# A change to a kernel

A Trainium2 kernel in raw Bass. Each change is traced through the code before it is run; then its result is given, and at the end why.

## The inputs

From the reference program:

~~~python
kernel_name = 'mk_conv_seq_d1_conv_nchw128_aab832'
_drawn_inputs = setup_inputs
def setup_inputs(seed: int = 0):
    np.random.seed(seed)
    _w = jnp.asarray
    def _rec_inputs():
        import jax
        import jax.numpy as jnp
        _gk = jax.random.key(seed)
        x = -0.0002928 + 1 * jax.random.normal(jax.random.fold_in(_gk, 1), (8, 128, 64, 64), jnp.float32)
        return x
    x = _rec_inputs()
    def _L0_conv_setup():
        import math
        import jax, jax.numpy as jnp
        import numpy as np
        def _unfold(x, kh, kw, dh, dw, ph, pw):
            n, c, h, w = x.shape
            xp = jnp.pad(x, ((0, 0), (0, 0), (ph, ph), (pw, pw)))
            patches = jnp.stack([xp[:, :, i * dh:i * dh + h, j * dw:j * dw + w] for i in range(kh) for j in range(kw)], axis=2)
            return patches
        key = jax.random.key(seed)
        k1, k2, k3, k4 = jax.random.split(key, 4)
        n, c, h, w = (8, 128, 64, 64)
        x = jax.random.normal(k1, (n, c, h, w), dtype=jnp.float32)
        p1_w = 0.1 * jax.random.normal(k2, (1, c, h, 1), dtype=jnp.float32)
        p7_w = jax.random.normal(k3, (c, c), dtype=jnp.float32) / np.sqrt(c)
        p10_w = jax.random.normal(k4, (c * 21, c // 4), dtype=jnp.float32) / np.sqrt(c // 4)
        return {'x': x, 'p1_w': p1_w, 'p7_w': p7_w, 'p10_w': p10_w}
    _L0_conv_all = _L0_conv_setup()
    _L0_conv_in = {k: v for k, v in _L0_conv_all.items() if k in ('p1_w', 'p7_w', 'p10_w', )}
    del _L0_conv_all
    return {
        "x": x,
        "L0_conv_p1_w": _L0_conv_in["p1_w"],
        "L0_conv_p7_w": _L0_conv_in["p7_w"],
        "L0_conv_p10_w": _L0_conv_in["p10_w"],
    }
def setup_inputs(seed=0):
    import zlib
    import numpy as np
    out = dict(_drawn_inputs(seed))
    spreads = {}
    factors = {}
    for name, (base, spread) in spreads.items():
        noise = np.random.default_rng([zlib.crc32(name.encode()), seed]).standard_normal(out[name].shape)
        drawn = base * np.exp(spread * noise) if base else spread * noise
        out[name] = jnp.asarray(drawn.astype(out[name].dtype))
    for name, factor in factors.items():
        out[name] = (out[name] * factor).astype(out[name].dtype)
    return out
~~~

## The kernel

This version passes the check below. Lines that stand in the diff are not repeated here, as marked.

~~~python
from contextlib import ExitStack
import concourse.bass as bass
from concourse import mybir
P = 128
N_IMG, C, H, W = 8, 128, 64, 64
GROUPS = 4
CG = C // GROUPS
KH, KW = 3, 7
TAPS = KH * KW
PIX = H * W
HALF = 512
QUARTER = 2 * HALF
ROWS_F = 16
PHASES = 4
# ... lines 15 to 22 stand in the diff
SCALE = 1.0 / ((H * W) ** 0.5 * (C * TAPS) ** 0.5)
FIFTH = -1.0 / 5.0
LAST = N_IMG - 1
UNITS = N_IMG * GROUPS
SMALL = 16 * 3
# ... lines 28 to 36 stand in the diff
        def bank(name):
            return ctx.enter_context(nc.psum_tensor(name, [P, HALF], F32))
        def sem(name):
# ... lines 40 to 46 stand in the diff
        relu_pad = sb("relu_pad", [P, 2, ROWS_F, RB_W])
        pair_sum = sb("pair_sum", [P, ROWS_F, PS_W])
        box = sb("box", [P, 2, QUARTER])
        base = sb("base", [P, 8, HALF])
        t2 = sb("t2", [P, 8, HALF])
        t1T = sb("t1T", [P, 2, BLOCKS, C])
        yT = sb("yT", [P, 2, BLOCKS, C])
        p1T_sb = sb("p1T_sb", [P, 2, C])
# ... lines 55 to 74 stand in the diff
        pq_done = sem("pq_done")
        q_copied = sem("q_copied")
        seeded = sem("seeded")
        m_done = sem("m_done")
        y_turned = sem("y_turned")
        t1_ready = sem("t1_ready")
        a_done = sem("a_done")
# ... lines 82 to 87 stand in the diff
        t13_done = sem("t13_done")
        out_ready = sem("out_ready")
        stored = [sem(f"stored{h}") for h in range(8)]
        U_STEPS = 3
        BOX_STEPS = 3
        def wait(eng, s, value):
            if value > 0:
                eng.wait_ge(s, value)
        block = ctx.enter_context(nc.Block())
# ... lines 97 to 109 stand in the diff
                sp.dma_start(xn[:, f, :], x_nat[n, :, f, :]).then_inc(xn_loaded[f], 16)
            def load_pixels(n):
                wait(sp, a_done, n)
                for q in range(4):
                    e, j = q // 2, 8 * (q % 2)
                    sp.dma_start(t1T[:, e, j:j + 8, :], x_pix[n, :, e, j:j + 8, :]).then_inc(xp_loaded[q], 16)
            def store(n, h):
                if n < 0:
                    return
                sp.wait_ge(out_ready, 8 * n + h + 1)
                sp.dma_start(out[n, :, h * HALF:(h + 1) * HALF], base[:, h, :]).then_inc(stored[h], 16)
            load_weights(0)
            load_group(0)
            load_weights(1)
            load_group(1)
            load_weights(2)
            load_weights(3)
            sp.dma_start(p1_sb[:], p1).then_inc(small_loaded, 16)
            sp.dma_start(p7_sb[:], p7T).then_inc(small_loaded, 16)
            sp.dma_start(p1T_sb[:], p1T).then_inc(small_loaded, 16)
# ... lines 130 to 153 stand in the diff
                sp.wait_ge(stored[h], 16 * N_IMG)
        @block.gpsimd
        def _(pool):
            def t1_part(n, q):
                e, j = q // 4, 4 * (q % 4)
                pool.wait_ge(xp_loaded[q // 2], 16 * (n + 1))
                part = t1T[:, e, j:j + 4, :]
                nc.gpsimd.tensor_tensor(part, part, p1T_sb[:, e, :].unsqueeze(1).broadcast_to([P, 4, C]),
                                        ALU.mult).then_inc(t1_ready, 1)
            def t2_half(n, h):
                f = h // 2
                pool.wait_ge(xn_loaded[f], 16 * (n + 1))
                wait(pool, t13_done, 8 * (n - 1) + h + 1)
                x_half = xn[:, f, (h % 2) * HALF:(h % 2 + 1) * HALF].rearrange("p (a b) -> p a b", b=W)
                factor = p1_plus[:, 8 * h:8 * h + 8].unsqueeze(2).broadcast_to([P, 8, W])
                nc.gpsimd.tensor_tensor(t2[:, h, :].rearrange("p (a b) -> p a b", b=W), x_half, factor,
                                        ALU.mult).then_inc(t2_ready, 1)
            pool.wait_ge(small_loaded, SMALL)
            nc.gpsimd.tensor_scalar_add(p1_plus[:], p1_sb[:], 1.0).then_inc(p1_plus_ready, 1)
            pool.wait_ge(p1_plus_ready, 1)
            for n in range(N_IMG):
                for q in range(8):
                    t1_part(n, q)
                for h in range(8):
                    t2_half(n, h)
        @block.scalar
        def _(act):
            def copy(dst, src, scale=1.0):
                return nc.scalar.activation(dst, src, ACT.Copy, scale=scale)
            def half_weights(g):
                act.wait_ge(w_loaded[g], 16)
# ... lines 185 to 221 stand in the diff
            def weights(g):
                dve.wait_ge(w_loaded[g], 16)
                step = U_STEPS * g
                nc.vector.tensor_tensor(u_sum[:, g % 2, :], u_planes[:, g, U_0, :], u_planes[:, g, U_3, :],
                                        ALU.add).then_inc(u_steps, 1)
                dve.wait_ge(half_ready, g + 1)
                dve.wait_ge(u_steps, step + 1)
                nc.vector.scalar_tensor_tensor(
                    out=u_planes[:, g, U_1, :], in0=u_sum[:, g % 2, :], scalar=0.5, in1=u_planes[:, g, U_2, :],
                    op0=ALU.mult, op1=ALU.add).then_inc(u_steps, 1)
                dve.wait_ge(u_steps, step + 2)
# ... lines 233 to 266 stand in the diff
                n, g = u // GROUPS, u % GROUPS
# ... lines 268 to 300 stand in the diff
                dve.wait_ge(t13_done, 8 * n + h + 1)
                dve.wait_ge(base_ready, 8 * n + h + 1)
                nc.vector.tensor_tensor(base[:, h, :], at[:], base[:, h, :], ALU.max).then_inc(out_ready, 1)
# ... lines 304 to 402 stand in the diff
                for t in range(2 * BLOCKS):
                    e, j = t // BLOCKS, t % BLOCKS
                    last = nc.tensor.matmul(ps_t13[:, 0:P], yT[:, e, j, :], t1T[:, e, j, :],
                                            start=(t == 0), stop=(t == 2 * BLOCKS - 1))
                last.then_inc(a_done, 1)
            def p7_half(n, h):
                if n < 0:
# ... lines 410 to 419 stand in the diff
                pe.wait_ge(aT_ready, n + 1)
                pe.wait_ge(t2_ready, 8 * n + h + 1)
# ... lines 422 to 474 stand in the diff
    from concourse.bass_utils import run_bass_kernel_spmd
    x = np.asarray(inputs["x"])
    p1 = np.asarray(inputs["L0_conv_p1_w"])
    p7 = np.asarray(inputs["L0_conv_p7_w"])
    p10 = np.asarray(inputs["L0_conv_p10_w"])
# ... lines 480 to 487 stand in the diff
        "x_pix": x_pix,
        "x_conv": x_conv,
# ... lines 490 to 496 stand in the diff
    out = nc.dram_tensor("out", (N_IMG, C, PIX), F32, kind="ExternalOutput").ap()
    conv_seq_kernel(nc, *args, out)
    result = run_bass_kernel_spmd(nc, [arrays], core_ids=[0]).results[0]["out"]
    return np.ascontiguousarray(result).reshape(N_IMG, C, H, W)
~~~

## The check

Each version is built for the chip and then run in the instruction-level simulator with its race detector on. The run must end, and the outputs must be finite and agree with the reference within bounds. A version can fail by a data race, a semaphore race, a deadlock, NaN or inf, wrong values, a read of memory that it has not written, or a refusal by the build. The simulator fills memory that was never written with NaN and refuses most reads of bytes that still belong to an earlier tile.

## Change 1, to the kernel above

~~~diff
--- before.py
+++ after.py
@@ -15,8 +15,9 @@
 BLOCKS = 16
 BLOCKS_PAD = 18
 PAIRS = 32
-JW = 3
-WCOLS = JW * P
+TILE = 64
+WCOLS = 4 * TILE
+SETS = 3
 RB_W = W + 12
 PS_W = W + 6
 LO = 6
@@ -28,9 +29,9 @@
 F32 = mybir.dt.float32
 ALU = mybir.AluOpType
 ACT = mybir.ActivationFunctionType
+U_0, U_2, U_3, U_1 = range(4)
 V_0, V_2, V_1, V_3 = range(4)
-U_0, U_2, U_3, U_1 = range(4)
-def conv_seq_kernel(nc, x_nat, x_pix, x_conv, p1, p1T, p7T, w_toep, out):
+def conv_seq_kernel(nc, x_nat, x_pix, x_conv, p1, p1T, p7T, w_tiles, out):
     with ExitStack() as ctx:
         def sb(name, shape):
             return ctx.enter_context(nc.sbuf_tensor(name, shape, F32))
@@ -40,7 +41,7 @@
             return ctx.enter_context(nc.semaphore(name))
         u_planes = sb("u_planes", [P, GROUPS, 4, WCOLS])
         u_sum = sb("u_sum", [P, 2, WCOLS])
-        xw = sb("xw", [P, 2, 2, BLOCKS_PAD, PAIRS + 1])
+        xw = sb("xw", [P, 3, 2, BLOCKS_PAD, PAIRS + 1])
         v_planes = sb("v_planes", [P, 3, 4, BLOCKS_PAD, PAIRS])
         q_sb = sb("q_sb", [P, HALF])
         xn = sb("xn", [P, 4, QUARTER])
@@ -55,20 +56,24 @@
         p1_sb = sb("p1_sb", [P, H])
         p1_plus = sb("p1_plus", [P, H])
         p7_sb = sb("p7_sb", [P, P])
+        p7_fifth = sb("p7_fifth", [P, P])
         aT = sb("aT", [P, 2, P])
-        ps_one = bank("ps_one")
-        ps_two = bank("ps_two")
-        ps_y = [[bank(f"ps_y{b}{e}") for e in range(2)] for b in range(2)]
+        ps_y = [[bank(f"ps_y{s}{e}") for e in range(2)] for s in range(SETS)]
         ps_p7 = bank("ps_p7")
         ps_t13 = bank("ps_t13")
-        tail_banks = [ps_t13, ps_p7, ps_one, ps_two, ps_y[0][0], ps_y[0][1], ps_y[1][0], ps_y[1][1]]
+        tail_banks = [ps_t13, ps_y[0][0], ps_y[0][1], ps_y[1][0], ps_y[1][1], ps_y[2][0], ps_y[2][1], ps_p7]
+        tail_p7_banks = {4: ps_y[2][0], 5: ps_y[2][1], 6: ps_y[0][0], 7: ps_y[0][1]}
+        def p7_bank(n, h):
+            return tail_p7_banks.get(h, ps_p7) if n == LAST else ps_p7
         w_loaded = [sem(f"w_loaded{g}") for g in range(GROUPS)]
         small_loaded = sem("small_loaded")
-        xw_loaded = [sem(f"xw_loaded{b}") for b in range(2)]
+        xw_loaded = [sem(f"xw_loaded{b}") for b in range(3)]
         xn_loaded = [sem(f"xn_loaded{f}") for f in range(4)]
         xp_loaded = [sem(f"xp_loaded{q}") for q in range(4)]
         zeroed = sem("zeroed")
         p1_plus_ready = sem("p1_plus_ready")
+        p7_scaled = sem("p7_scaled")
+        p7_bank_set = sem("p7_bank_set")
         half_ready = sem("half_ready")
         u_steps = sem("u_steps")
         v_ready = sem("v_ready")
@@ -82,6 +87,7 @@
         aT_ready = sem("aT_ready")
         relu_ready = sem("relu_ready")
         box_steps = sem("box_steps")
+        x_seeded = sem("x_seeded")
         p7_done = sem("p7_done")
         base_ready = sem("base_ready")
         t2_ready = sem("t2_ready")
@@ -97,13 +103,12 @@
         @block.sync
         def _(sp):
             def load_weights(g):
-                sp.dma_start(u_planes[:, g, 0:3, :], w_toep[g]).then_inc(w_loaded[g], 16)
+                sp.dma_start(u_planes[:, g, 0:3, :], w_tiles[g]).then_inc(w_loaded[g], 16)
             def load_group(u):
                 if u >= UNITS:
                     return
-                wait(sp, v_ready, 3 * (u - 2) + 3)
-                n, g = u // GROUPS, u % GROUPS
-                sp.dma_start(xw[:, u % 2], x_conv[n, g]).then_inc(xw_loaded[u % 2], 16)
+                wait(sp, v_ready, 3 * (u - 3) + 3)
+                sp.dma_start(xw[:, u % 3], x_conv[u // GROUPS, u % GROUPS]).then_inc(xw_loaded[u % 3], 16)
             def load_natural(n, f):
                 wait(sp, t2_ready, 8 * (n - 1) + 2 * f + 2)
                 wait(sp, base_ready, 8 * (n - 1) + 2 * f + 2)
@@ -130,24 +135,25 @@
             load_group(2)
             for n in range(N_IMG):
                 u = GROUPS * n
+                load_group(u + 3)
+                load_natural(n, 0)
+                store(n - 2, 5)
+                load_natural(n, 1)
                 store(n - 2, 6)
-                load_group(u + 3)
+                load_group(u + 4)
                 store(n - 2, 7)
-                load_natural(n, 0)
-                load_natural(n, 1)
-                load_group(u + 4)
+                load_natural(n, 2)
                 load_pixels(n)
-                load_natural(n, 2)
+                load_group(u + 5)
                 store(n - 1, 0)
+                store(n - 1, 1)
                 load_natural(n, 3)
-                store(n - 1, 1)
-                load_group(u + 5)
-                for h in range(2, 5):
-                    store(n - 1, h)
+                store(n - 1, 2)
                 load_group(u + 6)
-                store(n - 1, 5)
-            store(LAST - 1, 6)
-            store(LAST - 1, 7)
+                store(n - 1, 3)
+                store(n - 1, 4)
+            for h in range(5, 8):
+                store(LAST - 1, h)
             for h in range(8):
                 store(LAST, h)
             for h in range(8):
@@ -185,37 +191,80 @@
                 copy(u_planes[:, g, U_2, :], u_planes[:, g, U_2, :], 0.5).then_inc(half_ready, 1)
             def copy_two(u):
                 act.wait_ge(pq_done, u + 1)
-                copy(q_sb[:], ps_two[:]).then_inc(q_copied, 1)
+                wait(act, seeded, 2 * u)
+                copy(q_sb[:], ps_y[u % SETS][1][:]).then_inc(q_copied, 1)
             def relu(n, f):
+                if n < 0:
+                    return
                 i = 4 * n + f
                 act.wait_ge(xn_loaded[f], 16 * (n + 1))
                 wait(act, box_steps, BOX_STEPS * (i - 1))
                 nc.scalar.activation(relu_pad[:, i % 2, :, LO:LO + W],
                                      xn[:, f, :].rearrange("p (a b) -> p a b", b=W),
                                      ACT.Relu).then_inc(relu_ready, 1)
+            def seed_x(n, h):
+                if n < 0:
+                    return
+                i = 8 * n + h
+                act.wait_ge(xn_loaded[h // 2], 16 * (n + 1))
+                act.wait_ge(p7_bank_set, 1)
+                wait(act, base_ready, i)
+                if n == LAST and h >= 4:
+                    act.wait_ge(y_turned, 2 * (UNITS - 1))
+                copy(p7_bank(n, h)[:], xn[:, h // 2, (h % 2) * HALF:(h % 2 + 1) * HALF]).then_inc(x_seeded, 1)
+            def base_half(n, h):
+                if n < 0:
+                    return
+                act.wait_ge(p7_done, 8 * n + h + 1)
+                wait(act, stored[h], 16 * n)
+                copy(base[:, h, :], p7_bank(n, h)[:]).then_inc(base_ready, 1)
             def turn_a(n):
+                if n < 0:
+                    return
                 act.wait_ge(a_done, n + 1)
                 copy(aT[:, n % 2, :], ps_t13[:, 0:P], SCALE).then_inc(aT_ready, 1)
             half_weights(0)
             half_weights(1)
+            act.wait_ge(small_loaded, SMALL)
+            copy(p7_fifth[:], p7_sb[:], FIFTH).then_inc(p7_scaled, 1)
             for n in range(N_IMG):
                 u = GROUPS * n
+                relu(n - 1, 3)
+                base_half(n - 1, 2)
+                seed_x(n - 1, 3)
                 copy_two(u)
+                base_half(n - 1, 3)
+                seed_x(n - 1, 4)
                 if n == 0:
                     half_weights(2)
-                if n:
-                    relu(n - 1, 3)
+                relu(n, 0)
+                base_half(n - 1, 4)
+                seed_x(n - 1, 5)
                 copy_two(u + 1)
+                base_half(n - 1, 5)
+                seed_x(n - 1, 6)
+                turn_a(n - 1)
                 if n == 0:
                     half_weights(3)
-                relu(n, 0)
-                if n:
-                    turn_a(n - 1)
+                relu(n, 1)
+                base_half(n - 1, 6)
+                seed_x(n - 1, 7)
                 copy_two(u + 2)
-                relu(n, 1)
+                base_half(n - 1, 7)
+                seed_x(n, 0)
+                relu(n, 2)
+                base_half(n, 0)
+                seed_x(n, 1)
                 copy_two(u + 3)
-                relu(n, 2)
+                base_half(n, 1)
+                seed_x(n, 2)
             relu(LAST, 3)
+            base_half(LAST, 2)
+            seed_x(LAST, 3)
+            base_half(LAST, 3)
+            for h in range(4, 8):
+                seed_x(LAST, h)
+                base_half(LAST, h)
             turn_a(LAST)
         @block.vector
         def _(dve):
@@ -233,34 +282,26 @@
                 nc.vector.scalar_tensor_tensor(
                     out=u_planes[:, g, U_2, :], in0=u_sum[:, g % 2, :], scalar=0.5, in1=u_planes[:, g, U_2, :],
                     op0=ALU.mult, op1=ALU.subtract).then_inc(u_steps, 1)
-            def planes_low(u):
+            def planes(u):
                 if u >= UNITS:
                     return
-                b = u % 2
-                dve.wait_ge(xw_loaded[b], 16 * (u // 2 + 1))
+                b = u % 3
+                dve.wait_ge(xw_loaded[b], 16 * (u // 3 + 1))
                 wait(dve, m_done, u - 2)
                 second = xw[:, b, 0, :, 1:PAIRS + 1].unsqueeze(1).broadcast_to([P, 2, BLOCKS_PAD, PAIRS])
-                nc.vector.tensor_tensor(v_planes[:, u % 3, V_0:V_2 + 1], xw[:, b, :, :, 0:PAIRS], second,
+                nc.vector.tensor_tensor(v_planes[:, b, V_0:V_2 + 1], xw[:, b, :, :, 0:PAIRS], second,
                                         ALU.subtract).then_inc(v_ready, 1)
-            def plane_one(u):
-                if u >= UNITS:
-                    return
-                b = u % 2
-                nc.vector.tensor_tensor(v_planes[:, u % 3, V_1], xw[:, b, 1, :, 0:PAIRS],
-                                        xw[:, b, 0, :, 1:PAIRS + 1], ALU.add).then_inc(v_ready, 1)
-            def plane_three(u):
-                if u >= UNITS:
-                    return
-                b = u % 2
-                nc.vector.tensor_tensor(v_planes[:, u % 3, V_3], xw[:, b, 1, :, 1:PAIRS + 1],
-                                        xw[:, b, 1, :, 0:PAIRS], ALU.subtract).then_inc(v_ready, 1)
+                nc.vector.tensor_tensor(v_planes[:, b, V_1], xw[:, b, 1, :, 0:PAIRS], xw[:, b, 0, :, 1:PAIRS + 1],
+                                        ALU.add).then_inc(v_ready, 1)
+                nc.vector.tensor_tensor(v_planes[:, b, V_3], xw[:, b, 1, :, 1:PAIRS + 1], xw[:, b, 1, :, 0:PAIRS],
+                                        ALU.subtract).then_inc(v_ready, 1)
             def seeds(u):
-                b = u % 2
+                one, two = ps_y[u % SETS]
                 dve.wait_ge(pq_done, u + 1)
                 dve.wait_ge(q_copied, u + 1)
-                wait(dve, y_turned, 2 * (u - 2) + 2)
-                nc.vector.tensor_tensor(ps_y[b][0][:], ps_one[:], q_sb[:], ALU.subtract).then_inc(seeded, 1)
-                nc.vector.tensor_tensor(ps_y[b][1][:], ps_one[:], q_sb[:], ALU.add).then_inc(seeded, 1)
+                nc.vector.tensor_tensor(two[:], one[:], q_sb[:], ALU.add).then_inc(seeded, 1)
+                dve.wait_ge(seeded, 2 * u + 1)
+                nc.vector.tensor_tensor(one[:], one[:], q_sb[:], ALU.subtract).then_inc(seeded, 1)
             def turn_y(u):
                 if u < 0:
                     return
@@ -268,33 +309,27 @@
                 dve.wait_ge(m_done, u + 1)
                 wait(dve, a_done, n)
                 for e in range(2):
-                    nc.vector.transpose(yT[:, e, :, CG * g:CG * (g + 1)], ps_y[u % 2][e][:].rearrange(
+                    nc.vector.transpose(yT[:, e, :, CG * g:CG * (g + 1)], ps_y[u % SETS][e][:].rearrange(
                         "p (j r) -> p j r", r=PAIRS)).then_inc(y_turned, 1)
-            def box_sums(n, f):
+            def box_two(n, f):
                 if n < 0:
                     return
                 i = 4 * n + f
-                step = BOX_STEPS * i
                 dve.wait_ge(relu_ready, i + 1)
                 wait(dve, p7_done, 2 * i - 2)
                 r = relu_pad[:, i % 2]
-                dst = box[:, f % 2, :].rearrange("p (a b) -> p a b", b=W)
                 nc.vector.tensor_tensor(pair_sum[:], r[:, :, 0:PS_W], r[:, :, 3:3 + PS_W],
                                         ALU.add).then_inc(box_steps, 1)
-                dve.wait_ge(box_steps, step + 1)
-                nc.vector.tensor_tensor(dst, pair_sum[:, :, 0:W], pair_sum[:, :, 6:6 + W],
-                                        ALU.add).then_inc(box_steps, 1)
-                dve.wait_ge(box_steps, step + 2)
-                nc.vector.tensor_tensor(dst, dst, r[:, :, 12:12 + W], ALU.add).then_inc(box_steps, 1)
-            def base_half(n, h):
-                if n < 0:
-                    return
-                dve.wait_ge(p7_done, 8 * n + h + 1)
-                wait(dve, stored[h], 16 * n)
-                nc.vector.scalar_tensor_tensor(
-                    out=base[:, h, :], in0=ps_p7[:], scalar=FIFTH,
-                    in1=xn[:, h // 2, (h % 2) * HALF:(h % 2 + 1) * HALF],
-                    op0=ALU.mult, op1=ALU.add).then_inc(base_ready, 1)
+                dve.wait_ge(box_steps, BOX_STEPS * i + 1)
+                nc.vector.tensor_tensor(box[:, f % 2, :].rearrange("p (a b) -> p a b", b=W), pair_sum[:, :, 0:W],
+                                        pair_sum[:, :, 6:6 + W], ALU.add).then_inc(box_steps, 1)
+            def box_last(n, f):
+                if n < 0:
+                    return
+                i = 4 * n + f
+                dst = box[:, f % 2, :].rearrange("p (a b) -> p a b", b=W)
+                dve.wait_ge(box_steps, BOX_STEPS * i + 2)
+                nc.vector.tensor_tensor(dst, dst, relu_pad[:, i % 2, :, 12:12 + W], ALU.add).then_inc(box_steps, 1)
             def max_half(n, h, at=ps_t13):
                 if n < 0:
                     return
@@ -304,99 +339,111 @@
             nc.vector.memset(relu_pad[:, 1], 0.0).then_inc(zeroed, 1)
             nc.vector.memset(relu_pad[:, 0], 0.0).then_inc(zeroed, 1)
             weights(0)
-            planes_low(0)
-            plane_one(0)
-            plane_three(0)
+            planes(0)
             weights(1)
             for n in range(N_IMG):
                 u = GROUPS * n
-                base_half(n - 1, 2)
                 turn_y(u - 2)
-                planes_low(u + 1)
-                max_half(n - 2, 6)
-                plane_one(u + 1)
-                base_half(n - 1, 3)
-                plane_three(u + 1)
+                planes(u + 1)
+                max_half(n - 2, 5)
                 if n == 0:
                     weights(2)
+                box_two(n - 1, 2)
                 seeds(u)
+                box_last(n - 1, 2)
+                max_half(n - 2, 6)
+                turn_y(u - 1)
+                planes(u + 2)
                 max_half(n - 2, 7)
-                box_sums(n - 1, 3)
-                base_half(n - 1, 4)
-                turn_y(u - 1)
-                planes_low(u + 2)
-                base_half(n - 1, 5)
-                plane_one(u + 2)
-                base_half(n - 1, 6)
-                plane_three(u + 2)
                 if n == 0:
                     weights(3)
+                box_two(n - 1, 3)
                 seeds(u + 1)
-                base_half(n - 1, 7)
-                box_sums(n, 0)
+                box_last(n - 1, 3)
+                turn_y(u)
+                planes(u + 3)
                 max_half(n - 1, 0)
-                turn_y(u)
-                planes_low(u + 3)
                 max_half(n - 1, 1)
-                plane_one(u + 3)
+                box_two(n, 0)
+                seeds(u + 2)
+                box_last(n, 0)
                 max_half(n - 1, 2)
-                seeds(u + 2)
-                plane_three(u + 3)
+                turn_y(u + 1)
+                planes(u + 4)
                 max_half(n - 1, 3)
-                box_sums(n, 1)
-                base_half(n, 0)
-                turn_y(u + 1)
-                planes_low(u + 4)
+                box_two(n, 1)
+                seeds(u + 3)
+                box_last(n, 1)
                 max_half(n - 1, 4)
-                plane_one(u + 4)
-                base_half(n, 1)
-                seeds(u + 3)
-                plane_three(u + 4)
-                max_half(n - 1, 5)
-                box_sums(n, 2)
             turn_y(UNITS - 2)
-            base_half(LAST, 2)
+            box_two(LAST, 2)
+            box_last(LAST, 2)
+            max_half(LAST - 1, 5)
+            box_two(LAST, 3)
             turn_y(UNITS - 1)
-            box_sums(LAST, 3)
+            box_last(LAST, 3)
             max_half(LAST - 1, 6)
-            base_half(LAST, 3)
             max_half(LAST - 1, 7)
-            for h in range(4, 8):
-                base_half(LAST, h)
             for h in range(8):
                 max_half(LAST, h, tail_banks[h])
         @block.tensor
         def _(pe):
-            def block_of(dst, u, weights, data, jw, start=False):
-                return nc.tensor.matmul(dst[:], u_planes[:, u % GROUPS, weights, P * jw:P * (jw + 1)],
-                                 v_planes[:, u % 3, data, jw:jw + BLOCKS, :].rearrange("p j r -> p (j r)"),
-                                 start=start, stop=(jw == JW - 1), skip_group_check=True)
-            def planes_one_two(u, between=None):
+            def tiles(dst, u, half, weights, data, i, start=False):
+                rows = slice(TILE * half, TILE * half + TILE)
+                for pair in range(2):
+                    jw = i if half else i + pair
+                    k = 2 * pair + i
+                    last = nc.tensor.matmul(
+                        dst[TILE * pair:TILE * pair + TILE, :],
+                        u_planes[rows, u % GROUPS, weights, TILE * k:TILE * k + TILE],
+                        v_planes[rows, u % 3, data, jw:jw + BLOCKS, :].rearrange("p j r -> p (j r)"),
+                        start=start, stop=False, skip_group_check=True)
+                return last
+            def planes_one_two_first(u):
+                if u >= UNITS:
+                    return
+                one, two = ps_y[u % SETS]
                 pe.wait_ge(v_ready, 3 * u + 2)
                 if u < GROUPS:
                     pe.wait_ge(u_steps, U_STEPS * u + U_STEPS)
-                wait(pe, seeded, 2 * u)
-                block_of(ps_one, u, U_1, V_1, 0, True)
-                block_of(ps_one, u, U_1, V_1, 1)
-                if between is not None:
-                    between()
-                block_of(ps_two, u, U_2, V_2, 0, True)
-                block_of(ps_two, u, U_2, V_2, 1)
-                block_of(ps_one, u, U_1, V_1, 2)
-                block_of(ps_two, u, U_2, V_2, 2).then_inc(pq_done, 1)
-            def planes_zero_three(u, between=None):
-                b = u % 2
+                wait(pe, y_turned, 2 * (u - SETS) + 2)
+                for i in range(2):
+                    tiles(one, u, 0, U_1, V_1, i, i == 0)
+                    tiles(two, u, 1, U_2, V_2, i, i == 0)
+            def planes_one_two_second(u):
+                if u >= UNITS:
+                    return
+                one, two = ps_y[u % SETS]
+                for i in range(2):
+                    tiles(two, u, 0, U_2, V_2, i)
+                    last = tiles(one, u, 1, U_1, V_1, i)
+                last.then_inc(pq_done, 1)
+            def planes_zero_three_first(u):
+                if u < 0:
+                    return
+                even, odd = ps_y[u % SETS]
                 pe.wait_ge(seeded, 2 * u + 2)
                 pe.wait_ge(v_ready, 3 * u + 3)
-                block_of(ps_y[b][0], u, U_0, V_0, 0)
-                block_of(ps_y[b][0], u, U_0, V_0, 1)
-                if between is not None:
-                    between()
-                block_of(ps_y[b][1], u, U_3, V_3, 0)
-                block_of(ps_y[b][1], u, U_3, V_3, 1)
-                block_of(ps_y[b][0], u, U_0, V_0, 2)
-                block_of(ps_y[b][1], u, U_3, V_3, 2).then_inc(m_done, 1)
+                for i in range(2):
+                    tiles(even, u, 0, U_0, V_0, i)
+                    tiles(odd, u, 1, U_3, V_3, i)
+            def planes_zero_three_second(u):
+                if u < 0:
+                    return
+                even, odd = ps_y[u % SETS]
+                for i in range(2):
+                    tiles(odd, u, 0, U_3, V_3, i)
+                    last = tiles(even, u, 1, U_0, V_0, i)
+                last.then_inc(m_done, 1)
+            def first_half(u):
+                planes_one_two_first(u)
+                planes_zero_three_first(u - 1)
+            def second_half(u):
+                planes_one_two_second(u)
+                planes_zero_three_second(u - 1)
             def y_times_t1(n):
+                if n < 0:
+                    return
                 pe.wait_ge(y_turned, 8 * n + 8)
                 pe.wait_ge(t1_ready, 8 * n + 8)
                 wait(pe, out_ready, 8 * n)
@@ -410,10 +457,11 @@
                     return
                 pe.wait_ge(box_steps, BOX_STEPS * (4 * n + h // 2 + 1))
                 if n == 0 and h == 0:
-                    pe.wait_ge(small_loaded, SMALL)
-                wait(pe, base_ready, 8 * n + h)
-                nc.tensor.matmul(ps_p7[:], p7_sb[:], box[:, (h // 2) % 2, (h % 2) * HALF:(h % 2 + 1) * HALF],
-                                 start=True, stop=True).then_inc(p7_done, 1)
+                    pe.wait_ge(p7_scaled, 1)
+                pe.wait_ge(x_seeded, 8 * n + h + 1)
+                nc.tensor.matmul(p7_bank(n, h)[:], p7_fifth[:],
+                                 box[:, (h // 2) % 2, (h % 2) * HALF:(h % 2 + 1) * HALF],
+                                 start=False, stop=False, skip_group_check=True).then_inc(p7_done, 1)
             def t13_half(n, h, at=ps_t13):
                 if n < 0:
                     return
@@ -422,53 +470,66 @@
                 if at is ps_t13:
                     wait(pe, out_ready, 8 * n + h)
                 nc.tensor.matmul(at[:], aT[:, n % 2, :], t2[:, h, :], start=True, stop=True).then_inc(t13_done, 1)
-            pe.wait_ge(zeroed, 1)
-            zeros = relu_pad[:, 1].rearrange("p a b -> p (a b)")
-            for b in range(2):
-                for e in range(2):
-                    nc.tensor.matmul(ps_y[b][e][:], zeros[:, 0:P], zeros[:, 0:HALF], start=True, stop=True)
             for n in range(N_IMG):
                 u = GROUPS * n
-                planes_one_two(u, lambda: t13_half(n - 2, 6))
+                first_half(u)
+                if n == 0:
+                    pe.wait_ge(zeroed, 1)
+                    zeros = relu_pad[:, 1].rearrange("p a b -> p (a b)")
+                    nc.tensor.matmul(ps_p7[:], zeros[:, 0:P], zeros[:, 0:HALF], start=True,
+                                     stop=True).then_inc(p7_bank_set, 1)
+                p7_half(n - 1, 2)
+                t13_half(n - 2, 5)
+                second_half(u)
                 p7_half(n - 1, 3)
-                if n:
-                    planes_zero_three(u - 1, lambda: t13_half(n - 2, 7))
+                t13_half(n - 2, 6)
+                first_half(u + 1)
                 p7_half(n - 1, 4)
-                planes_one_two(u + 1, lambda: p7_half(n - 1, 5))
+                t13_half(n - 2, 7)
+                second_half(u + 1)
+                p7_half(n - 1, 5)
+                y_times_t1(n - 1)
+                first_half(u + 2)
+                t13_half(n - 1, 0)
                 p7_half(n - 1, 6)
-                if n:
-                    y_times_t1(n - 1)
-                planes_zero_three(u, lambda: p7_half(n - 1, 7))
-                t13_half(n - 1, 0)
-                planes_one_two(u + 2, lambda: t13_half(n - 1, 1))
+                t13_half(n - 1, 1)
+                second_half(u + 2)
+                p7_half(n - 1, 7)
                 t13_half(n - 1, 2)
-                planes_zero_three(u + 1, lambda: t13_half(n - 1, 3))
+                first_half(u + 3)
                 p7_half(n, 0)
-                planes_one_two(u + 3, lambda: t13_half(n - 1, 4))
+                t13_half(n - 1, 3)
+                second_half(u + 3)
                 p7_half(n, 1)
-                planes_zero_three(u + 2, lambda: t13_half(n - 1, 5))
-                p7_half(n, 2)
-            planes_zero_three(UNITS - 1)
+                t13_half(n - 1, 4)
+            first_half(UNITS)
+            p7_half(LAST, 2)
+            t13_half(LAST - 1, 5)
+            second_half(UNITS)
+            p7_half(LAST, 3)
             t13_half(LAST - 1, 6)
-            p7_half(LAST, 3)
+            p7_half(LAST, 4)
+            p7_half(LAST, 5)
             t13_half(LAST - 1, 7)
-            for h in range(4, 8):
-                p7_half(LAST, h)
+            p7_half(LAST, 6)
+            p7_half(LAST, 7)
             y_times_t1(LAST)
             pe.wait_ge(base_ready, 8 * LAST + 8)
             for h in range(8):
                 t13_half(LAST, h, tail_banks[h])
-def toeplitz(p10):
+def weight_tiles(p10):
     import numpy as np
     w = p10.reshape(GROUPS, CG, KH, KW, CG)
-    out = np.zeros((GROUPS, PHASES, CG, KH, JW, PHASES, CG), p10.dtype)
-    for jw in range(JW):
-        for t in range(PHASES):
-            for s in range(PHASES):
-                dw = PHASES * jw + t - s
-                if 0 <= dw < KW:
-                    out[:, t, :, :, jw, s, :] = w[:, :, :, dw, :]
-    return np.ascontiguousarray(out.reshape(GROUPS, P, KH, WCOLS))
+    out = np.zeros((GROUPS, PHASES, CG, KH, 2, 2, 2, CG), p10.dtype)
+    for t in range(PHASES):
+        for pair in range(2):
+            for i in range(2):
+                for s in range(2):
+                    jw = i if t >= 2 else i + pair
+                    dw = PHASES * jw + t - (2 * pair + s)
+                    if 0 <= dw < KW:
+                        out[:, t, :, :, pair, i, s, :] = w[:, :, :, dw, :]
+    return np.ascontiguousarray(out[:, :, :, [0, 1, 2]].reshape(GROUPS, P, KH, WCOLS))
 def kernel(**inputs):
     import numpy as np
     import concourse.bacc as bacc
@@ -480,8 +541,9 @@
     x_pix = np.ascontiguousarray(
         x.reshape(N_IMG, C, PAIRS, 2, BLOCKS, PHASES).transpose(0, 5, 2, 3, 4, 1)).reshape(N_IMG, P, 2, BLOCKS, C)
     xp = np.pad(x, ((0, 0), (0, 0), (1, 1), (3, PHASES * BLOCKS_PAD - W - 3)))
-    by_phase = xp.reshape(N_IMG, GROUPS, CG, PAIRS + 1, 2, BLOCKS_PAD, PHASES).transpose(0, 1, 6, 2, 4, 5, 3)
-    x_conv = np.ascontiguousarray(by_phase).reshape(N_IMG, GROUPS, P, 2, BLOCKS_PAD, PAIRS + 1)
+    x_conv = np.ascontiguousarray(
+        xp.reshape(N_IMG, GROUPS, CG, PAIRS + 1, 2, BLOCKS_PAD, PHASES).transpose(0, 1, 6, 2, 4, 5, 3)).reshape(
+            N_IMG, GROUPS, P, 2, BLOCKS_PAD, PAIRS + 1)
     p1_rows = p1.reshape(C, PAIRS, 2).transpose(1, 2, 0)
     arrays = {
         "x_nat": np.ascontiguousarray(x.reshape(N_IMG, C, 4, QUARTER)),
@@ -490,7 +552,7 @@
         "p1": np.ascontiguousarray(p1.reshape(C, H)),
         "p1T": np.ascontiguousarray(np.broadcast_to(p1_rows, (PHASES, PAIRS, 2, C))).reshape(P, 2, C),
         "p7T": np.ascontiguousarray(p7.T),
-        "w_toep": toeplitz(p10),
+        "w_tiles": weight_tiles(p10),
     }
     nc = bacc.Bacc("TRN2", target_bir_lowering=False, num_devices=1)
     args = [nc.dram_tensor(name, a.shape, F32, kind="ExternalInput").ap() for name, a in arrays.items()]
~~~

### Trace

**Step 1, the hunks in order.**
- Constants: `JW` goes; `TILE = 64`, `WCOLS = 256` (was 384), `SETS = 3`.
- Buffers: `xw` has 3 slots; `p7_fifth` is new. `ps_one`/`ps_two` go; `ps_y` is 3x2 banks. `tail_banks`, `tail_p7_banks` and `p7_bank` change.
- Semaphores: three `xw_loaded`; new `p7_scaled`, `p7_bank_set`, `x_seeded`.
- SP: `load_group` with distance 3, new queue order.
- ACT: `copy_two` from `ps_y[u % SETS][1]`; `seed_x`; `base_half` arrives from DVE; `p7_fifth`; new order.
- DVE: `planes` merges three functions; `seeds` in place; the box is split in two; new order.
- PE: 64x64 `tiles`, halves; `p7_half` accumulates onto seeded x; a zero matmul for `ps_p7` only.
- Host: `weight_tiles`, `x_conv` regrouped.

**Step 2, space.** PSUM: 6 + 1 + 1 = 8 banks of 2 KiB, all used. SBUF: `u_planes` falls 24576 to 16384 bytes and `u_sum` by 1024; `xw` grows 4752 and `p7_fifth` adds 512. The total shrinks.

**Step 3, weights.** Do the dropped blocks hold only zeros? `dw = 4*jw + t - (2*pair + s)`. For t in {0,1}: pair 0 has t-s in -1..1, so jw 0 and 1 matter and jw=2 gives at least 7. Pair 1 has -3..-1, so jw 1 and 2 matter, which is `i + pair`. For t in {2,3}: pair 0 has 1..3 and pair 1 has -1..1, so jw 0 and 1. The column is pair*128 + i*64 + s*32 + co, equal to `TILE * k` with `k = 2 * pair + i`. Output partitions 64*pair + 32*s match the phase order. Index `[0, 1, 2]` keeps all three KH rows. `jw + BLOCKS` reaches 18, in bounds.

**Step 4, written bits in the conv banks.** `start=(i == 0)` applies to both pairs. Would pair 1's start clear pair 0's bits? The Trainium skill's PSUM page says the clear covers the bank on the quadrants written only; the pairs write partitions 0-63 and 64-127. Bank `one` starts with half 0 and `two` with half 1; later writes add. All 512 columns get their bits, so planes 0/3 add onto DVE's seeds.

**Step 5, row tiles.** Rows 0:64 and 64:128 may run together, and the PSUM page forbids one bank for both at once. In `planes_one_two_first`, half 0 goes to `one`, half 1 to `two`. The roles switch in `_second`. For u=1 the eight matmuls of `planes_zero_three_first(0)` stand between; for u=0 the full-row zero matmul does; for u=32 `p7_half(LAST, 2)` does. Units 0/3 switch across eight `planes_one_two_second` matmuls. No neighbouring pair targets one bank from two row tiles. Matmuls complete in program order, so `last.then_inc` covers all tiles.

**Step 6, seeds.** `copy_two(u)` needs pq_done u+1 and seeded 2u, which protects the single `q_sb`. `seeds(u)` waits q_copied u+1, so `two` has been read; it writes `two = one + q`, waits 2u+1, then `one = one - q`. Even gets minus, odd plus, as before. Each op has one PSUM input. PE resumes at 2u+2. Reuse at u=3 waits y_turned 2, unit 0 transposed.

**Step 7, x seeding.** Does `start=False` add onto ACT's x? `ps_p7` gets all its bits from the zero matmul, and `seed_x` waits `p7_bank_set`. No later start touches it before the tail. For n=7, h=4..7 use sets 2 and 0, last used by units 29 and 30, whose bits are set. The wait is y_turned 62 = 31 units turned. Unit 31 is in set 1. The result is x - p7*box/5, as before.

**Step 8, zero source.** `relu_pad[:, 1]` is memset first and PE waits zeroed 1. Could `relu(0, 1)` overwrite it before the matmul reads? It follows `copy_two(1)`, pq_done 2, which is later on PE. `relu(0, 0)` follows pq_done 1, hence u_steps issued behind both memsets on DVE's strict queue.

**Step 9, other reuse.** `xw` slot u%3 waits v_ready 3(u-3)+3, and DVE waits 16*(u//3+1): u=3 gives 32. `planes(3)` waits m_done 1, freeing v slot 0. `xn` reload waits base_ready 8(n-1)+2f+2, which follows both `seed_x` reads and the relu through box and p7. `base` waits stored 16n. Box i waits p7_done 2i-2, covering box i-2. `pair_sum` is rewritten only after the preceding `box_last`, which waited step 2.

**Step 10, deadlock, n=0.** DVE's `weights(2)` needs half_ready 3, after `copy_two(0)`, which needs only weights(0) and planes(0). Then seeds(0) runs. `weights(3)` needs half_ready 4, after `copy_two(1)` and `relu(0, 0)`; PE's second(1) needs seeded 2 and weights(1), both earlier. SP loads xn 0 after v_ready 3. No cycle.

**Step 11, middle trip n=3, u=12.** PE first(12), p7(2,2) with its seed from trip 2, t13(1,5), second(12). ACT base(2,2), seed(2,3), copy 12, base(2,3), seed(2,4). DVE max(1,5), box_two(2,2), seeds 12, box_last(2,2), whose completion frees relu(3,0). PE p7(2,4) needs that box and seed. `y_times_t1(2)` needs y_turned 24, from turn_y(11) before. turn_a(2) follows base(2,5), whose p7 precedes `y_times_t1`. p7(2,6) needs box_last(2,3), after seeds 13. relu(3,2) needs box_steps 39, from box_last(3,0) after seeds 14, and copy 14 stands earlier on ACT. p7(3,0) needs seed(3,0), after base(2,7).

**Step 12, SP on that trip.** `store(1, 5)` precedes base(2,5)'s need of stored[5]; stores 6 and 7 likewise. `load_natural(3, 1)` needs base(2,3), which depends on nothing later on SP. `load_natural(3, 2)` needs base(2,5), which needs relu(3,0), already loaded. Group 15 is queued first. `load_natural(3, 3)` needs base(2,7), behind relu(3,1), loaded. Group 18 needs planes(15). The chain advances.

**Step 13, tail.** turn_y(30) precedes seed(7,4). p7(7,4) follows t13(6,6), which needs max(6,5), placed after box_last(7,2). p7(7,6) follows t13(6,7), needing max(6,6) after turn_y(31). base(7,5..7) need stores of image 6, which SP issues next. PE waits base_ready 64 before taking the seeded banks; y_turned 64 precedes t13 into set 1.

**Step 14, legality.** Starts 0 and 64 agree with the tile rule. `stop=False` never closes a group; the tail's `start=True` matmuls use those banks without `skip_group_check`. The PSUM rules give last_mm no effect; how the group checker treats it is not printed, so a small doubt stays.

**Step 15, weighing.** No fault follows from the printed lines. The riskiest new access is the accumulation onto ACT-written x in `ps_y` banks, closed by `act.wait_ge(y_turned, 2 * (UNITS - 1))` and `pe.wait_ge(x_seeded, 8 * n + h + 1)`. The forecast is a pass, with the group checker and fp32 tiling as remaining risks.

Verdict before the run: it passes the check (chance of passing: 82 in 100).

### Result

The version failed with a data race.

~~~text
PsumBankConflict: PSUM bank conflict (core 0): PE WRITE(ps_y01) and the earlier PE WRITE(ps_y01) both use PSUM bank 1, partitions 0-31, and nothing orders them: the earlier instruction is PE instruction #7 and engine PE is only synchronized with PE instructions through #0. PSUM collision: two Tensor Engine matmuls from different row tiles (stationary operands at SBUF partitions 64 and 0, tiling mode 64x64) write the same PSUM bank quadrant (partitions 0-63 and 0-63) without ordering. The PE array runs different row tiles of one tiling mode concurrently; on trn2 this is NRT error 1004 (PSUM_COLLISION) at 4 or more fp32 columns per matmul and silently wrong sums at 1-2 columns.
Prior Instruction I-2257 :  PE Matmult out=[dt.float32@ps_y01_set:[[512, 64], [1, 512]]] in=[dt.float32@v_planes_set+442976:[[6912, 64], [1, 512]], dt.float32@u_planes_set+262464:[[4096, 64], [1, 64]]] start_tensor_calc=False stop_tensor_calc=False tile_size=(64, 64) tile_position=(64, 0) 
Current Instruction I-2261 :  PE Matmult out=[dt.float32@ps_y01_set:[[512, 64], [1, 512]]] in=[dt.float32@v_planes_set+576:[[6912, 64], [1, 512]], dt.float32@u_planes_set+256:[[4096, 64], [1, 64]]] start_tensor_calc=False stop_tensor_calc=False tile_size=(64, 64) tile_position=(0, 0) 
~~~

## Trying a fix

PE #7, I-2257, is the third-pass `tiles(two, 0, 1, U_2, V_2, 1)` matmul of pair 0: stationary rows at 64, `ps_y01`, partitions 0-63. I-2261 opens `planes_one_two_second(0)` with `tiles(two, u, 0, U_2, V_2, i)`: rows at 0, same partitions. Step 5 let intervening matmuls separate them; the zero matmul does not order them, and PE is synchronized only through #0. The changed row halves need PE to wait for its own first half. The same switch occurs in bank `one`, and in `even` and `odd` between `planes_zero_three_first` and `planes_zero_three_second`. Swapping halves cannot help: every bank needs both. Passing between the two pairs of functions already goes through `pq_done` and `seeded`; reuse goes through `y_turned`. Two counters, raised by each first half's last matmul, supply what is missing.

~~~diff
--- before.py
+++ after.py
@@ -82,4 +82,6 @@
         seeded = sem("seeded")
         m_done = sem("m_done")
+        one_two_half = sem("one_two_half")
+        zero_three_half = sem("zero_three_half")
         y_turned = sem("y_turned")
         t1_ready = sem("t1_ready")
@@ -410,9 +412,11 @@
                 for i in range(2):
                     tiles(one, u, 0, U_1, V_1, i, i == 0)
-                    tiles(two, u, 1, U_2, V_2, i, i == 0)
+                    last = tiles(two, u, 1, U_2, V_2, i, i == 0)
+                last.then_inc(one_two_half, 1)
             def planes_one_two_second(u):
                 if u >= UNITS:
                     return
                 one, two = ps_y[u % SETS]
+                pe.wait_ge(one_two_half, u + 1)
                 for i in range(2):
                     tiles(two, u, 0, U_2, V_2, i)
@@ -427,9 +431,11 @@
                 for i in range(2):
                     tiles(even, u, 0, U_0, V_0, i)
-                    tiles(odd, u, 1, U_3, V_3, i)
+                    last = tiles(odd, u, 1, U_3, V_3, i)
+                last.then_inc(zero_three_half, 1)
             def planes_zero_three_second(u):
                 if u < 0:
                     return
                 even, odd = ps_y[u % SETS]
+                pe.wait_ge(zero_three_half, u + 1)
                 for i in range(2):
                     tiles(odd, u, 0, U_3, V_3, i)
~~~

Each second half now waits until unit u's first half has completed, since matmuls complete in program order. Each counter rises once per unit, and count u + 1 is raised earlier on PE itself, so no cycle arises and the next increment follows the wait. Two semaphores are added and no memory. What remains is a second fault hidden behind the early stop, such as the accumulation onto seeded x or the tail's bank reuse. Chance of passing: 87 in 100.

The patched version passed the check.

The run confirms that with the two added waits the reported race is gone and that nothing hidden behind it fails the check; the patched version was not run on a chip. The patch cures the fault and keeps the 64x64 tiling. The reported pair is ordered by the `one_two_half` wait; no run tested the `zero_three_half` hunk alone. "third-pass" is false: `i` is 1, the second of two passes.

## Why change 1 failed

The deciding rule is in the Trainium skill's PSUM page: different row tiles may not access one bank at the same time, and software must order them. Queue position does not order them for the checker. The earlier kernel's `block_of` used all 128 rows, so it had no two row tiles. The skill measured real errors for overlapping row tiles; whether these writes overlap in time, and so harm on a chip, is unclear.

The trace in hindsight. Step 5 went wrong. It stated the right rule, then closed with "No neighbouring pair targets one bank from two row tiles". The rule concerns matmuls that nothing orders, not only neighbours in the queue.

Its "Matmuls complete in program order" supports a semaphore placed on the last tile; it does not keep two matmuls from running together. The p7 and t13 calls that stand between the halves at u=0 return at once because n < 0, and `pe.wait_ge(zeroed, 1)` waits on DVE's memset, not on an earlier tile.

Step 15's "No fault follows from the printed lines" is false for the same reason. It ranked "fp32 tiling" only as a remaining risk and named the seeded x as the riskiest access. The numbers recounted in steps 7 and 11 hold.

To carry over. When full-array matmuls are split into row tiles, list every bank in which two row tiles of one tiling mode write the same 32-partition quadrant, and look between them for an explicit drain or a semaphore wait, direct or through other engines, that follows the earlier tile's completion. Matmuls placed in between do not count as that ordering.
